# A change to a kernel

A Trainium2 kernel in raw Bass. Each change is traced through the code before it is run; then its result is given, and at the end why.

## The inputs

From the reference program:

~~~python
kernel_name = 'mk_xattn_ffn_d1_seqx_r2_a9c83a'
_drawn_inputs = setup_inputs
def setup_inputs(seed: int=0):
    np.random.seed(seed)
    _w = jnp.asarray
    def _rec_inputs():
        import jax
        import jax.numpy as jnp
        _rk = jax.random.key(seed)
        x = -7.109e-05 + 0.9999 * jax.random.normal(jax.random.fold_in(_rk, 1), (8, 224, 2048), jnp.float32)
        _lenS = 224 - jax.random.randint(jax.random.fold_in(_rk, 7), (8,), 0, max(1, 224 // 4) + 1, jnp.int32)
        _lenS2 = 750 - jax.random.randint(jax.random.fold_in(_rk, 8), (8,), 0, max(1, 750 // 4) + 1, jnp.int32)
        _ctx_4096P = jax.random.normal(jax.random.fold_in(_rk, 11), (8, 16, 2048), jnp.float32)
        _ctx_4096c = jax.random.dirichlet(jax.random.fold_in(_rk, 511), 0.3 * jnp.ones((16,), jnp.float32), (8, 750))
        _ctx_4096t = jnp.einsum('bsk,bkd->bsd', _ctx_4096c, _ctx_4096P)
        _ctx_4096t = _ctx_4096t * jax.lax.rsqrt(jnp.mean(jnp.square(_ctx_4096t)) + 1e-12) * 0.953939
        ctx_4096 = -0.00010331 + 0.999899 * (_ctx_4096t + 0.3 * jax.random.normal(jax.random.fold_in(_rk, 611), (8, 750, 2048), jnp.float32))
        return (x, ctx_4096)
    x, ctx_4096 = _rec_inputs()
    def _L0_xattn_setup():
        import jax, jax.numpy as jnp
        import numpy as np
        key = jax.random.key(seed)
        k1, k2 = jax.random.split(key)
        B, Lq, Lk, D = (16, 512, 1024, 2048)
        query = jax.random.normal(k1, (B, Lq, D), dtype=jnp.float32)
        key_t = jax.random.normal(k2, (B, Lk, D), dtype=jnp.float32)
        return {'query': query, 'key': key_t}
    _L0_xattn_all = _L0_xattn_setup()
    _L0_xattn_in = {k: v for k, v in _L0_xattn_all.items() if k in ()}
    del _L0_xattn_all
    def _L0_ffn_setup():
        import jax, jax.numpy as jnp
        import numpy as np
        TOP_K = 2
        SCALING = 32.0 / 64.0
        key = jax.random.key(seed)
        ks = jax.random.split(key, 6)
        Bsz, S, Din, Dout, R, E = (4, 1024, 2048, 2048, 64, 16)
        x = jax.random.normal(ks[0], (Bsz, S, Din), dtype=jnp.float32)
        base_w = jax.random.normal(ks[1], (Dout, Din), dtype=jnp.float32) * 0.02
        base_b = jax.random.normal(ks[2], (Dout,), dtype=jnp.float32) * 0.02
        A = jax.random.normal(ks[3], (R, Din), dtype=jnp.float32) * (1.0 / np.sqrt(Din))
        B = jax.random.normal(ks[4], (E, Dout, R), dtype=jnp.float32) * 0.02
        router_w = jax.random.normal(ks[5], (E, Din), dtype=jnp.float32) * 0.02
        return {'x': x, 'base_w': base_w, 'base_b': base_b, 'A': A, 'B': B, 'router_w': router_w}
    _L0_ffn_all = _L0_ffn_setup()
    _L0_ffn_in = {k: v for k, v in _L0_ffn_all.items() if k in ('base_w', 'base_b', 'A', 'B', 'router_w')}
    del _L0_ffn_all
    return {'x': x, 'ctx_4096': ctx_4096, 'L0_ffn_base_w': _L0_ffn_in['base_w'], 'L0_ffn_base_b': _L0_ffn_in['base_b'], 'L0_ffn_A': _L0_ffn_in['A'], 'L0_ffn_B': _L0_ffn_in['B'], 'L0_ffn_router_w': _L0_ffn_in['router_w']}
def setup_inputs(seed=0):
    import zlib
    import numpy as np
    out = dict(_drawn_inputs(seed))
    spreads = {}
    factors = {'L0_ffn_base_b': 5.508}
    for name, (base, spread) in spreads.items():
        noise = np.random.default_rng([zlib.crc32(name.encode()), seed]).standard_normal(out[name].shape)
        drawn = base * np.exp(spread * noise) if base else spread * noise
        out[name] = jnp.asarray(drawn.astype(out[name].dtype))
    for name, factor in factors.items():
        out[name] = (out[name] * factor).astype(out[name].dtype)
    return out
~~~

## The kernel

This version passes the check below. Parts that the changes do not touch are left out, as marked.

~~~python
from contextlib import ExitStack
import concourse.bass as bass
from concourse import mybir
ALU = mybir.AluOpType
ACT = mybir.ActivationFunctionType
AX = mybir.AxisListType
F32 = mybir.dt.float32
F32R = mybir.dt.float32r
P = 128
BANK = 512
EPS = 1e-5
TOP_EPS = 1e-6
SCALING = 0.5
STATS = 6
def as_f32(ap):
    return ap.bitcast(F32)
def at_least(eng, sem, value):
    if isinstance(value, int) and value <= 0:
        return
# ... lines 20 to 25 stand in the diff
ROUTE_AT = {6: (0, 2), 8: (2, 5), 9: (5, 8), 10: (8, 11), 12: (11, 14), 13: (14, 17), 14: (17, 20), 15: (20, ROUTE)}
def build_identity(pool, ident, sem):
    pool.memset(ident[:, :], 0.0).then_inc(sem, 1)
    pool.wait_ge(sem, 1)
    pool.affine_select(out=ident[:, :], in_=ident[:, :], compare_op=ALU.not_equal, fill=1.0, base=0,
                       pattern=[[-1, P]], channel_multiplier=1).then_inc(sem, 1)
def xattn_ffn_kernel(nc, x, ctx, W, bias, A, Bw, router, out):
    NB, LQ, D = x.shape
    LK = ctx.shape[1]
    R, E = A.shape[0], router.shape[0]
    QT = LQ // 2
    NQ = 2
    KD = D // P
    NT = -(-LK // P)
    FULL = LK // P
    REST = LK - FULL * P
    CH = D // BANK
    RE = R + E
# ... lines 44 to 46 left out
    assert LQ == NQ * QT and D == CH * BANK and RE <= P and G % P == 0
    T = NB * LQ
    TT = T // P
    KB = KG
    KW = W.shape[1] // P
    K = KB + KW
    NC = D // BANK
    OT = BANK // P
    PK = 4
    NP = K // PK
    BP = KB // PK
    RING = 3
    EP = PK * P // R
    WB = 2
    assert T % P == 0 and TT % 2 == 0 and NP % RING == 0 and K % WB == 0 and D == W.shape[0]
    x2_d = nc.dram_tensor("x2_scratch", [T, D], F32).ap()
    xT_d = nc.dram_tensor("xT_scratch", [P, KD, T], F32).ap()
    gT_d = nc.dram_tensor("gT_scratch", [P, KG, T], F32).ap()
    out = out.rearrange("b s d -> (b s) d")
    x_v = x.rearrange("b (q p) d -> b p q d", p=QT)
    x2_v = x2_d.rearrange("(b q p) d -> b p q d", q=NQ, p=QT)
    NX = KD // 4
# ... lines 69 to 81 stand in the diff
    TIMES = {"pre": 1, "first": 1, "mid": NB - 2, "last": 1, "tail": 1}
    assert all(len(jobs) % 2 == 0 for jobs in JOBS.values())
    def number(stage, b, job, kinds):
        of = {name: [j for j in jobs if j[0] in kinds] for name, jobs in JOBS.items()}
        before = 0
        for name in JOBS:
            if name == stage:
                break
            before += TIMES[name] * len(of[name])
        n = of[stage].index(job)
        if stage == "mid":
            return b * len(of["mid"]) + (before - len(of["mid"]) + n)
        return before + n
    def job_no(stage, b, name, n=0):
        return number(stage, b, (name, n), {j[0] for jobs in JOBS.values() for j in jobs})
    def act_no(stage, b, name, n=0):
        return number(stage, b, (name, n), BY_ACT)
    def slot_of(stage, name, n=0):
        return JOBS[stage].index((name, n)) % 2
    with ExitStack() as stack:
        def sb(name, shape, dt=F32, of=stack):
            return of.enter_context(nc.sbuf_tensor(name, shape, dt))
        def sem(name):
            return stack.enter_context(nc.semaphore(name))
        ident = sb("ident", [P, P])
        gated = sb("gated", [QT, NQ, G])
        gT_st = sb("gT_st", [P, KG, LQ])
        hT = sb("hT", [RE, LQ])
        hn = sb("hn", [QT, NQ, RE])
# ... lines 111 to 116 left out
        rs1 = sb("rs1", [QT, NQ])
        rs2 = sb("rs2", [QT, NQ])
        nb1 = sb("nb1", [QT, NQ])
        nb2 = sb("nb2", [QT, NQ])
        mhalf = sb("mhalf", [QT, NQ])
        nmax = sb("nmax", [QT, NQ])
# ... lines 123 to 129 left out
        with ExitStack() as first:
            ctxT_h = sb("ctxT_h", [P, CT, LK], F32R, first)
            ctxT_l = sb("ctxT_l", [P, CT, LK], F32R, first)
            prob = sb("prob", [QT, NQ, NT * P], F32, first)
            xn = sb("xn", [QT, NQ, D], F32, first)
            val_h = sb("val_h", [P, NR, BANK], F32R, first)
            val_l = sb("val_l", [P, NR, BANK], F32R, first)
            eT_h = sb("eT_h", [P, NQ, NT, QT], F32R, first)
            eT_l = sb("eT_l", [P, NQ, NT, QT], F32R, first)
            raw = sb("raw", [P, NT, D], F32, first)
            x2 = sb("x2", [QT, NQ, D], F32, first)
            nT_h = sb("nT_h", [P, KD, LQ], F32R, first)
            nT_l = sb("nT_l", [P, KD, LQ], F32R, first)
            xT_st = sb("xT_st", [P, KD, LQ], F32, first)
            ar_h = sb("ar_h", [P, KD, RE], F32R, first)
            ar_l = sb("ar_l", [P, KD, RE], F32R, first)
# ... lines 146 to 149 left out
        a_l[0] = sb("a_l0", [P, K, P], F32R)
        w_hl = sb("w_hl", [P, K, 2, BANK], F32R)
        a_h[1] = sb("a_h1", [P, K, P], F32R)
        a_l[1] = sb("a_l1", [P, K, P], F32R)
        res = sb("res", [P, 2, BANK])
# ... lines 155 to 162 stand in the diff
        raw_loaded = [sem(f"raw_loaded{c}") for c in range(CH)]
        xn_loaded = sem("xn_loaded")
        xres_loaded = sem("xres_loaded")
        filled = sem("filled")
        high_done = sem("high_done")
        drained = sem("drained")
        score_step = sem("score_step")
        scores_done = sem("scores_done")
        max_ready = sem("max_ready")
        exp_done = sem("exp_done")
# ... lines 173 to 179 left out
        stat1, aggr1, var1, rstd1, bias1 = (sem(f"ln1_{n}") for n in ("stats", "aggr", "var", "rstd", "bias"))
        stat2, aggr2, var2, rstd2, bias2 = (sem(f"ln2_{n}") for n in ("stats", "aggr", "var", "rstd", "bias"))
        ln1_done = sem("ln1_done")
        ln2_done = sem("ln2_done")
        xT_staged = sem("xT_staged")
        xT_stored = sem("xT_stored")
        gT_stored = sem("gT_stored")
# ... lines 187 to 210 left out
        def load_piece(eng, c, p):
            s = p % RING
            if p >= BP:
                cols = slice((p - BP) * PK * P, (p - BP + 1) * PK * P)
                src = W[bass.ds(c * BANK, BANK), cols].rearrange("(o p) i -> p o i", p=P)
                eng.dma_start(piece[:, s, :, :], src).then_inc(piece_loaded[s], 16)
            else:
                for o in range(OT):
                    src = Bw[p * EP:(p + 1) * EP, bass.ds(c * BANK + o * P, P), :].rearrange("e p r -> p e r")
                    dst = piece[:, s, o, :].rearrange("p (e r) -> p e r", e=EP)
                    eng.dma_start(dst, src).then_inc(piece_loaded[s], 16)
# ... lines 222 to 225 left out
        def _(sp):
            def load_raw(b, c):
                cols = slice(c * BANK, (c + 1) * BANK)
                sp.dma_start(raw[:, 0:FULL, cols],
                             ctx[b, 0:FULL * P, cols].rearrange("(t p) d -> p t d", p=P)).then_inc(raw_loaded[c], 16)
                sp.dma_start(raw[0:REST, FULL, cols], ctx[b, FULL * P:LK, cols]).then_inc(raw_loaded[c], 16)
            def one(b, stage):
                last = stage == "last"
                if not last:
                    if stage == "first":
                        sp.wait_ge(filled, job_no("pre", 0, "qT", NX - 1) + 1)
                    else:
                        sp.wait_ge(filled, job_no("mid", b, "ctxT", 0))
                    sp.dma_start(xn[:, :, :], x_v[b + 1]).then_inc(xn_loaded, 16)
                if stage != "first":
                    sp.wait_ge(filled, job_no(stage, b, "x2T", NX - 1) + 1)
                sp.dma_start(x2[:, :, :], x_v[b]).then_inc(xres_loaded, 16)
                for c in range(CH):
# ... lines 244 to 257 stand in the diff
                sp.wait_ge(xT_staged, (b + 1) * NX)
                sp.dma_start(xT_d[:, :, bass.ds(b * LQ, LQ)], xT_st[:, :, :]).then_inc(xT_stored, 16)
            def store_gT(b, drained_gT):
                sp.wait_ge(drained, drained_gT)
                sp.dma_start(gT_d[:, :, bass.ds(b * LQ, LQ)], gT_st[:, :, :]).then_inc(gT_stored, 16)
            def load_tile(c, t):
                g = c * TT + t
                at_least(sp, ag_low, g)
                sp.dma_start(a_raw[:, 0:KB, :], gT_d[:, :, bass.ds(t * P, P)]).then_inc(ag_loaded, 16)
                at_least(sp, ax_low, g)
                sp.dma_start(a_raw[:, KB:K, :], xT_d[:, :, bass.ds(t * P, P)]).then_inc(ax_loaded, 16)
            def load_res(c, t, par, half):
                at_least(sp, out_stored[par], half * 16)
                sp.dma_start(res[:, par, :], x2_d[bass.ds(t * P, P), bass.ds(c * BANK, BANK)]).then_inc(
                    res_loaded[par], 16)
            def load_bias(c):
# ... lines 274 to 282 stand in the diff
            sp.dma_start(an[0:R, :], A).then_inc(ar_loaded, 16)
            sp.dma_start(an[R:RE, :], router).then_inc(ar_loaded, 16)
            sp.wait_ge(consts_ready, 1)
            for c in range(CH):
                load_raw(0, c)
            one(0, "first")
            with sp.Fori(1, NB - 1) as b:
                one(b, "mid")
            one(NB - 1, "last")
            load_bias(0)
            sp.wait_ge(filled, job_no("tail", NB, "hid") + 1)
            load_res(0, 0, 0, 0)
            store_xT(NB - 1)
            load_tile(0, 1)
            load_res(0, 1, 1, 0)
            store_gT(NB - 1, drained_gT=job_no("tail", NB, "gT", NG - 1) + 1)
            sp.wait_ge(xT_stored, NB * 16)
            sp.wait_ge(gT_stored, NB * 16)
# ... lines 301 to 308 stand in the diff
            def take(no):
                at_least(pe, drained, no - 1)
            def scores_of(b, stage):
                job = lambda k: job_no(stage, b, "ctxT", k)
                def transpose_block(k):
                    if k % (KD // CH) == 0:
                        pe.wait_ge(raw_loaded[k // (KD // CH)], b * 32 + 32)
                    take(job(k))
                    slot = slot_of(stage, "ctxT", k)
                    for t in range(NT):
                        rows = P if t < FULL else REST
                        last = pe.transpose(work[:, slot, t * P:t * P + rows],
                                            raw[0:rows, t, k * P:(k + 1) * P], ident[0:rows, 0:rows])
                    last.then_inc(filled, 1)
                transpose_block(0)
                transpose_block(1)
# ... lines 325 to 332 stand in the diff
                        cl = ctxT_l[:, k % CT, lo:hi]
                        pe.matmul(out, qh, ch, start=(k == 0), stop=False)
                        pe.matmul(out, qh, cl, start=False, stop=False)
                        last = pe.matmul(out, ql, ch, start=False, stop=(k == KD - 1))
# ... lines 337 to 342 stand in the diff
                    last.then_inc(score_step, 1)
                for q in range(NQ):
                    for k in (KD - 2, KD - 1):
                        pe.wait_ge(drained, job(k) + 1)
                        last = products(k, q)
                    last.then_inc(scores_done, 1)
            def transpose_rows(stage, b, name, src, n):
                take(job_no(stage, b, name, n))
                slot = slot_of(stage, name, n)
                for i in range(4):
                    k = 4 * n + i
                    for q in range(NQ):
                        at = (i // 2) * BANK + (i % 2) * LQ + q * QT
# ... lines 356 to 374 stand in the diff
                pe.wait_ge(drained, job_no(stage, b, "hid") + 1)
                slot = slot_of(stage, "hN")
                for q in range(NQ):
                    last = pe.transpose(work[0:QT, slot, q * RE:(q + 1) * RE],
                                        hT[:, q * QT:(q + 1) * QT], ident[0:RE, 0:RE])
                last.then_inc(filled, 1)
            def exps_T(stage, b):
                for q in range(NQ):
                    pe.wait_ge(exp_done, b * NQ + q + 1)
                    take(job_no(stage, b, "eT", q))
                    slot = slot_of(stage, "eT", q)
                    for t in range(NT):
                        at = (t // 3) * BANK + (t % 3) * QT
                        last = pe.transpose(work[:, slot, at:at + QT],
                                            prob[:, q, t * P:(t + 1) * P], ident[0:QT, 0:QT])
                    last.then_inc(filled, 1)
            def outputs_of(stage, b):
                pe.wait_ge(drained, job_no(stage, b, "eT", NQ - 1) + 1)
                for e in range(CH * NT):
                    c, t = e // NT, e % NT
                    if stage != "first":
                        if e == HN_AT:
                            hidden_back(stage, b)
                        if e in GT_AT:
                            pe.wait_ge(gated_done, b * NQ)
                            transpose_rows(stage, b, "gT", gated, GT_AT.index(e))
                    if stage != "last" and e in QT_AT:
                        pe.wait_ge(ln1_done, b * NQ + 2 * NQ)
                        transpose_rows(stage, b, "qT", xn, QT_AT.index(e))
                    if t == 0 and c >= 2:
# ... lines 405 to 411 stand in the diff
                        pe.matmul(out, eh, vl, start=False, stop=False)
                        last = pe.matmul(out, el, vh, start=False, stop=(t == NT - 1))
                    last.then_inc(val_used, 1)
# ... lines 415 to 424 stand in the diff
                for n in range(NG):
                    transpose_rows("tail", NB, "gT", gated, n)
            def transpose_weights(c, k):
                p, kk = k // PK, k % PK
                if kk == 0:
                    pe.wait_ge(piece_loaded[p % RING], piece_count(c, p))
                if isinstance(c, int) and c == 0 and k < WB:
                    pe.wait_ge(x2_done, (NB - 1) * (NQ * CH) + NQ * (CH - 1))
                else:
                    pe.wait_ge(w_ready, c * K + k - WB + 1)
                for o in range(OT):
                    last = pe.transpose(wT[:, k % WB, o * P:(o + 1) * P],
                                        piece[:, p % RING, o, kk * P:(kk + 1) * P], ident[:, :])
                last.then_inc(w_filled, 1)
# ... lines 439 to 444 left out
            def block_products(g, k, par):
                if k == KB:
                    pe.wait_ge(ax_low, g + 1)
                o = acc[:, par, :]
                pe.matmul(o, a_h[par][:, k, :], w_hl[:, k, 0, :], start=(k == 0), stop=False)
                pe.matmul(o, a_h[par][:, k, :], w_hl[:, k, 1, :], start=False, stop=False)
                last = pe.matmul(o, a_l[par][:, k, :], w_hl[:, k, 0, :], start=False, stop=(k == K - 1))
                if k == K - 1:
                    last.then_inc(tile_done, 1)
            def tile(g, par):
                start_tile(g)
                for k in range(K):
                    block_products(g, k, par)
            def chunk(c, more, hooks):
                g0 = c * TT
                start_tile(g0)
                for k in range(K):
                    if k in hooks:
                        hooks[k]()
                    if k + WB < K:
                        transpose_weights(c, k + WB)
# ... lines 466 to 468 left out
                with pe.Fori(1, TT // 2 - 1) as i:
                    tile(g0 + i * 2, 0)
                    tile(g0 + i * 2 + 1, 1)
                tile(g0 + TT - 2, 0)
                start_tile(g0 + TT - 1)
                for k in range(K):
                    block_products(g0 + TT - 1, k, 1)
# ... lines 476 to 479 left out
            an = gated[0:RE, :, :].rearrange("p q g -> p (q g)")
            for n in range(2):
                for i in range(8):
                    k = 8 * n + i
                    at = (i // 4) * BANK + (i % 4) * RE
                    last = pe.transpose(work[:, n, at:at + RE], an[:, k * P:(k + 1) * P], ident[0:RE, 0:RE])
                last.then_inc(filled, 1)
            pe.wait_ge(ln1_done, NQ)
            for n in range(NX):
                transpose_rows("pre", 0, "qT", xn, n)
            one(0, "first")
            with pe.Fori(1, NB - 1) as b:
                one(b, "mid")
            one(NB - 1, "last")
            transpose_weights(0, 0)
            transpose_weights(0, 1)
            chunk(0, True, {
                X2T_AT: lambda: x2T_of("tail", NB, NB - 1, x2),
                HID_AT: lambda: hidden_of("tail", NB),
                HN_TAIL_AT: lambda: hidden_back("tail", NB),
                GT_TAIL_AT: gated_tail,
            })
            with pe.Fori(1, NC - 1) as c:
# ... lines 503 to 505 left out
        def _(act):
            def high(stage, b, name, n, out, cols, width):
                act.wait_ge(filled, job_no(stage, b, name, n) + 1)
                src = work[:, slot_of(stage, name, n), :].rearrange("p (k c) -> p k c", k=cols)[:, :, 0:width]
                act.activation(out, src, ACT.Copy).then_inc(high_done, 1)
            def ctx_high(stage, b, k):
                if k >= CT:
                    act.wait_ge(score_step, b * (KD - 2) + k - CT + 1)
                act.wait_ge(filled, job_no(stage, b, "ctxT", k) + 1)
                act.activation(ctxT_h[:, k % CT, :], work[:, slot_of(stage, "ctxT", k), 0:LK],
                               ACT.Copy).then_inc(high_done, 1)
            def four_blocks(tile, n):
                return tile[:, 4 * n:4 * n + 4, :].rearrange("p (k i) c -> p k (i c)", k=2)
            def normalise(out, tile, q, rstd, bias, sem_done):
                act.activation(out[:, q, :], tile[:, q, :], ACT.Identity, bias=bias[:, q:q + 1],
                               scale=rstd[:, q:q + 1]).then_inc(sem_done, 1)
            def value_high(b, e):
                at_least(act, val_used, b * (CH * NT) + e - NR + 1)
                c, t = e // NT, e % NT
                act.activation(val_h[:, e % NR, :], raw[:, t, c * BANK:(c + 1) * BANK],
# ... lines 526 to 532 stand in the diff
                act.activation(t16[1][:, :, :], t16[0][:, :, :], ACT.Exp).then_inc(rexp_done, 1)
            def one(b, stage):
                for k in range(KD):
                    ctx_high(stage, b, k)
                    if stage != "first" and k in (7, 9):
                        if k == 7:
# ... lines 539 to 558 stand in the diff
                    for p in range(RING):
# ... lines 560 to 565 stand in the diff
                        n = QT_AT.index(e - 3)
                        if stage == "mid" and n == 0:
                            act.wait_ge(xT_staged, b * NX)
                        high(stage, b, "qT", n, four_blocks(nT_h, n), 2, 2 * LQ)
            def weight_high(c, k, after_next):
                act.wait_ge(w_filled, c * K + k + 1)
                act.activation(w_hl[:, k, 0, :], wT[:, k % WB, :], ACT.Copy).then_inc(w_high, 1)
# ... lines 573 to 578 left out
            def split_g(g, par):
                act.wait_ge(ag_loaded, g * 16 + 16)
                act.activation(a_h[par][:, 0:KB, :], a_raw[:, 0:KB, :], ACT.Copy).then_inc(ag_high, 1)
            def split_x(g, par):
                act.wait_ge(ax_loaded, g * 16 + 16)
                act.activation(a_h[par][:, KB:K, :], a_raw[:, KB:K, :], ACT.Copy).then_inc(ax_high, 1)
            def split_high(g, par):
                if not (isinstance(g, int) and g < 2):
                    act.wait_ge(tile_done, g - 1)
                split_g(g, par)
                split_x(g, par)
            def store(c, t, par):
                act.wait_ge(out_ready, c * TT + t + 1)
                act.dma_start(out[bass.ds(t * P, P), bass.ds(c * BANK, BANK)], res[:, par, :]).then_inc(
                    out_stored[par], 16)
            def store_last(c):
                store(c - 1, TT - 1, 1)
            def chunk(c, more, after_next, hooks):
                g0 = c * TT
                for k in range(K):
                    if k in hooks:
                        hooks[k]()
                    if k + WB < K:
                        weight_high(c, k + WB, more)
# ... lines 603 to 605 left out
                with act.Fori(1, TT // 2 - 1) as i:
# ... lines 607 to 610 left out
                split_high(g0 + TT - 1, 1)
                store(c, TT - 2, 0)
                if more:
                    split_high(g0 + TT, 0)
                    weight_high(c + 1, 0, after_next)
                    weight_high(c + 1, 1, after_next)
            for n in range(2):
                high("pre", 0, "arT", n, ar_h[:, 8 * n:8 * n + 8, :].rearrange("p (k i) c -> p k (i c)", k=2), 2, 4 * RE)
            act.wait_ge(bias1, 1)
            for q in range(NQ):
                normalise(xn, xn, q, rs1, nb1, ln1_done)
            for n in range(NX):
                high("pre", 0, "qT", n, four_blocks(nT_h, n), 2, 2 * LQ)
            one(0, "first")
            with act.Fori(1, NB - 1) as b:
                one(b, "mid")
            one(NB - 1, "last")
            def normalise_last():
                act.wait_ge(bias2, NB)
                act.wait_ge(x2_stored, NB * 16)
                for q in range(NQ):
                    normalise(x2, x2, q, rs2, nb2, ln2_done)
            def x2T_last():
                for n in range(NX):
                    high("tail", NB, "x2T", n, four_blocks(nT_h, n), 2, 2 * LQ)
            def over_nT():
                act.wait_ge(xT_staged, NB * NX)
            def split_1():
                act.wait_ge(xT_stored, NB * 16)
# ... lines 640 to 645 left out
            chunk(0, True, True, {4: normalise_last, X2T_AT: x2T_last, NEXT_SPLIT_AT + 1: over_nT,
                                  16: lambda: routing_exp(NB - 1), K - WB: split_1})
            with act.Fori(1, NC - 2) as c:
                chunk(c, True, True, {2: lambda: store_last(c), NEXT_SPLIT_AT: lambda: split_high(c * TT + 1, 1)})
            for c in range(NC - 2, NC):
                chunk(c, c < NC - 1, False,
                      {2: lambda: store_last(c), NEXT_SPLIT_AT: lambda: split_high(c * TT + 1, 1)})
            store(NC - 1, TT - 1, 1)
            for par in range(2):
                act.wait_ge(out_stored[par], NC * (TT // 2) * 16)
        @block.vector
        def _(dve):
            def low(stage, b, name, n, high_part, low_part, cols, width):
                dve.wait_ge(high_done, act_no(stage, b, name, n) + 1)
                src = work[:, slot_of(stage, name, n), :].rearrange("p (k c) -> p k c", k=cols)[:, :, 0:width]
                dve.tensor_tensor(low_part, src, as_f32(high_part), ALU.subtract).then_inc(drained, 1)
            def ctx_low(stage, b, k):
                dve.wait_ge(high_done, act_no(stage, b, "ctxT", k) + 1)
                dve.tensor_tensor(ctxT_l[:, k % CT, :], work[:, slot_of(stage, "ctxT", k), 0:LK],
                                  as_f32(ctxT_h[:, k % CT, :]), ALU.subtract).then_inc(drained, 1)
            def four_blocks(tile, n):
                return tile[:, 4 * n:4 * n + 4, :].rearrange("p (k i) c -> p k (i c)", k=2)
            def value_low(b, e):
                c, t = e // NT, e % NT
                dve.wait_ge(val_high, b * (CH * NT) + e + 1)
                dve.tensor_tensor(val_l[:, e % NR, :], raw[:, t, c * BANK:(c + 1) * BANK],
                                  as_f32(val_h[:, e % NR, :]), ALU.subtract).then_inc(val_ready, 1)
            def stats(tile, st, sem_stat, i):
                q, c = i // CH, i % CH
                dve.bn_stats(st[:, q, c, :], tile[:, q, c * BANK:(c + 1) * BANK]).then_inc(sem_stat, 1)
# ... lines 676 to 680 left out
                dve.tensor_scalar(ve[:, :], mv[:, :, 1], EPS, None, ALU.add).then_inc(sem_var, 1)
            def shift(mv, rs, nb, sem_rstd, sem_bias, n):
                dve.wait_ge(sem_rstd, n + 1)
                dve.scalar_tensor_tensor(nb[:, :], mv[:, :, 0], -1.0, rs[:, :], ALU.mult,
                                         ALU.mult).then_inc(sem_bias, 1)
# ... lines 686 to 692 stand in the diff
                    dve.wait_ge(exp_done, b * NQ + NQ)
                    dve.reciprocal(rinv[:, :], rsum[:, :]).then_inc(rinv_ready, 1)
                    dve.wait_ge(xres_loaded, b * 16 + 16)
                    dve.wait_ge(rinv_ready, b + 1)
# ... lines 697 to 708 stand in the diff
                                work[0:QT, slot_of(stage, "hN"), 0:NQ * RE]).then_inc(drained, 1)
            def wide(v):
                return v.unsqueeze(2).to_broadcast([QT, NQ, E])
            rank_w = rank[:, :].unsqueeze(1).to_broadcast([QT, NQ, E])
            def route_steps(stage, b, of):
                logits = hn[:, :, R:RE]
# ... lines 715 to 717 left out
                return [
                    lambda: v.reduce_max(lmax, logits, AX.X),
                    lambda: v.tensor_tensor(z, logits, wide(lmax), ALU.subtract),
                    lambda: v.reduce_sum(s, ez, AX.X),
                    lambda: v.reciprocal(rs, s),
                    lambda: v.tensor_tensor(p, ez, wide(rs), ALU.mult),
                    lambda: v.reduce_max(m1, p, AX.X),
                    lambda: v.tensor_tensor(eq1, p, wide(m1), ALU.is_equal),
                    lambda: v.tensor_tensor(key1, eq1, rank_w, ALU.mult),
                    lambda: v.reduce_max(k1, key1, AX.X),
                    lambda: v.tensor_tensor(one1, key1, wide(k1), ALU.is_equal),
                    lambda: v.scalar_tensor_tensor(p_rest, one1, -2.0, p, ALU.mult, ALU.add),
                    lambda: v.reduce_max(m2, p_rest, AX.X),
                    lambda: v.tensor_tensor(eq2, p_rest, wide(m2), ALU.is_equal),
                    lambda: v.tensor_tensor(key2, eq2, rank_w, ALU.mult),
                    lambda: v.reduce_max(k2, key2, AX.X),
# ... lines 734 to 741 left out
            def run_route(stage, b, of, lo, hi):
                steps = route_steps(stage, b, of)
                assert len(steps) == ROUTE
                for n in range(lo, hi):
                    if n == 0:
                        dve.wait_ge(drained, job_no(stage, b, "hN") + 1)
                    else:
                        dve.wait_ge(route, of * ROUTE + n)
                    if n == 2:
                        dve.wait_ge(rexp_done, of + 1)
                    steps[n]().then_inc(route, 1)
            def gated_T(stage, b, of, n):
                if n == 0:
                    at_least(dve, gT_stored, of * 16)
                dve.wait_ge(filled, job_no(stage, b, "gT", n) + 1)
                src = work[:, slot_of(stage, "gT", n), :].rearrange("p (k c) -> p k c", k=2)[:, :, 0:2 * LQ]
# ... lines 758 to 763 stand in the diff
                        if k == 0:
                            dve.wait_ge(x2_done, b * (NQ * CH))
                        stats(x2, st2, stat2, 2 * k)
                        stats(x2, st2, stat2, 2 * k + 1)
                        if k == 3:
                            dve.wait_ge(stat2, b * (NQ * CH))
                    if old and k == 4:
                        aggregate(st2, mv2, aggr2)
                        variance(mv2, ve2, aggr2, var2, b - 1)
                    if old and k == 5:
                        shift(mv2, rs2, nb2, rstd2, bias2, b - 1)
                    if new and 6 <= k < 10:
                        if k == 6:
                            dve.wait_ge(xn_loaded, b * 16 + 32)
                        stats(xn, st1, stat1, 2 * (k - 6))
                        stats(xn, st1, stat1, 2 * (k - 6) + 1)
                        if k == 9:
                            dve.wait_ge(stat1, b * (NQ * CH) + 2 * NQ * CH)
                    if new and k == 10:
                        aggregate(st1, mv1, aggr1)
                        variance(mv1, ve1, aggr1, var1, b + 1)
                    if new and k == 11:
# ... lines 786 to 795 stand in the diff
                if old:
                    hidden_out(stage, b)
                for e in range(NR, CH * NT):
                    value_low(b, e)
                    c, t = e // NT, e % NT
                    if old and e == HN_AT + 3:
                        hidden_back(stage, b)
                    if old and e in ROUTE_AT:
                        run_route(stage, b, b - 1, *ROUTE_AT[e])
                    if new and e - 3 in QT_AT:
                        n = QT_AT.index(e - 3)
                        low(stage, b, "qT", n, four_blocks(nT_h, n), four_blocks(nT_l, n), 2, 2 * LQ)
                    if old and e - 3 in GT_AT:
                        gated_T(stage, b, b - 1, GT_AT.index(e - 3))
                    if c >= 1 and t == 3:
                        residual(b, c - 1)
                        if not new:
                            dve.wait_ge(x2_done, b * (NQ * CH) + c * NQ)
                            for q in range(NQ):
                                stats(x2, st2, stat2, q * CH + c - 1)
                residual(b, CH - 1)
            def weight_low(c, k):
                dve.wait_ge(w_high, c * K + k + 1)
                dve.tensor_tensor(w_hl[:, k, 1, :], wT[:, k % WB, :], as_f32(w_hl[:, k, 0, :]),
                                  ALU.subtract).then_inc(w_ready, 1)
            def split_low(g, par):
                dve.wait_ge(ax_high, g + 1)
                dve.tensor_tensor(a_l[par][:, KB:K, :], a_raw[:, KB:K, :], as_f32(a_h[par][:, KB:K, :]),
                                  ALU.subtract).then_inc(ax_low, 1)
            def finish(g, par):
                dve.wait_ge(res_ready, g + 1)
                dve.wait_ge(tile_done, g + 1)
                dve.tensor_tensor(res[:, par, :], acc[:, par, :], res[:, par, :], ALU.add).then_inc(out_ready, 1)
            def chunk(c, more, hooks):
                g0 = c * TT
                for k in range(K):
                    if k in hooks:
                        hooks[k]()
                    if k + WB < K:
                        weight_low(c, k + WB)
# ... lines 836 to 838 left out
                with dve.Fori(1, TT // 2 - 1) as i:
# ... lines 840 to 843 left out
                split_low(g0 + TT - 1, 1)
                finish(g0 + TT - 2, 0)
                if more:
                    split_low(g0 + TT, 0)
# ... lines 848 to 850 left out
            dve.memset(prob[:, :, LK:NT * P], 0.0).then_inc(consts_ready, 1)
# ... lines 852 to 854 left out
            for i in range(NQ * CH):
                stats(xn, st1, stat1, i)
# ... lines 857 to 859 left out
            shift(mv1, rs1, nb1, rstd1, bias1, 0)
            for n in range(2):
                eight = lambda tile: tile[:, 8 * n:8 * n + 8, :].rearrange("p (k i) c -> p k (i c)", k=2)
                low("pre", 0, "arT", n, eight(ar_h), eight(ar_l), 2, 4 * RE)
            for n in range(NX):
                low("pre", 0, "qT", n, four_blocks(nT_h, n), four_blocks(nT_l, n), 2, 2 * LQ)
            dve.wait_ge(consts_ready, 2 + E)
            one(0, "first")
            with dve.Fori(1, NB - 1) as b:
                one(b, "mid")
            one(NB - 1, "last")
            def last_stats():
                dve.wait_ge(x2_done, NB * NQ * CH)
                for q in range(NQ):
                    stats(x2, st2, stat2, q * CH + CH - 1)
# ... lines 875 to 877 left out
            def x2T_last():
                for n in range(NX):
                    low("tail", NB, "x2T", n, four_blocks(nT_h, n), four_blocks(nT_l, n), 2, 2 * LQ)
# ... lines 881 to 900 left out
        def _(pool):
# ... lines 902 to 904 left out
            def stage_xT(stage, b, of):
                if not (isinstance(of, int) and of == 0):
                    at_least(pool, xT_stored, of * 16)
                for n in range(NX):
                    pool.wait_ge(drained, job_no(stage, b, "x2T", n) + 1)
# ... lines 910 to 912 left out
            def gate(of):
                pool.wait_ge(route, of * ROUTE + ROUTE)
# ... lines 915 to 923 left out
            def add_bias(c, g, par, half):
                pool.wait_ge(bias_loaded, c * 16 + 16)
                pool.wait_ge(res_loaded[par], half * 16 + 16)
                pool.tensor_tensor(res[:, par, :], res[:, par, :], bias_b[:, :], ALU.add).then_inc(res_ready, 1)
# ... lines 928 to 930 left out
            def pair(c, i):
                for par in range(2):
                    tile(c, c * TT + i * 2 + par, par, c * (TT // 2) + i)
# ... lines 934 to 977 left out
~~~

## The check

Each version is built for the chip and then run in the instruction-level simulator with its race detector on. The run must end, and the outputs must be finite and agree with the reference within bounds. A version can fail by a data race, a semaphore race, a deadlock, NaN or inf, wrong values, a read of memory that it has not written, or a refusal by the build. The simulator fills memory that was never written with NaN and refuses most reads of bytes that still belong to an earlier tile.

## Change 1, to the kernel above

~~~diff
--- before.py
+++ after.py
@@ -20,6 +20,7 @@
     eng.wait_ge(sem, value)
 ROUTE = 22
 HN_AT = 2
+LN1_AT = (4, 6)
 QT_AT = (8, 10, 12, 14)
 GT_AT = (18, 20)
 ROUTE_EXP_AT = 7
@@ -69,13 +70,16 @@
     NG = KG // 4
     def group(name, n):
         return [(name, i) for i in range(n)]
-    BEFORE = group("ctxT", KD)
+    X2T_AFTER = (KD - 3, KD - 2, KD - 1)
+    BEFORE = [j for k in range(KD) for j in [("ctxT", k)] +
+              ([("x2T", X2T_AFTER.index(k))] if k in X2T_AFTER else [])] + [("x2T", NX - 1)]
+    HID_EARLY = KD - 4
     OLD = [("hid", 0), ("hN", 0)]
     JOBS = {
         "pre": group("arT", 2) + group("qT", NX),
-        "first": BEFORE + group("eT", NQ) + group("qT", NX),
-        "mid": BEFORE + group("x2T", NX) + group("eT", NQ) + OLD + group("qT", NX) + group("gT", NG),
-        "last": BEFORE + group("x2T", NX) + group("eT", NQ) + OLD + group("gT", NG),
+        "first": group("ctxT", KD) + group("eT", NQ) + group("qT", NX),
+        "mid": BEFORE + group("eT", NQ) + OLD + group("qT", NX) + group("gT", NG),
+        "last": BEFORE + group("eT", NQ) + OLD + group("gT", NG),
         "tail": group("x2T", NX) + OLD + group("gT", NG),
     }
     BY_ACT = ("arT", "qT", "ctxT", "x2T", "eT")
@@ -155,8 +159,14 @@
         bias_b = sb("bias_b", [P, BANK])
         scores = stack.enter_context(nc.psum_tensor("scores", [P, NQ, 2 * BANK], F32))
         work = stack.enter_context(nc.psum_tensor("work", [P, 2, 2 * BANK], F32))
-        acc = scores[:, 1, :].rearrange("p (i c) -> p i c", i=2)
-        wT = scores[:, 0, :].rearrange("p (i c) -> p i c", i=WB)
+        CUT = LK - 2 * P
+        S_OFF = BANK - CUT
+        all_scores = lambda q: scores[0:QT, q, S_OFF:S_OFF + LK]
+        hid_place = lambda stage: (work[0:RE, slot_of(stage, "hid"), 0:LQ] if stage == "tail"
+                                   else scores[0:RE, 0, 0:LQ])
+        assert 0 <= S_OFF < BANK
+        acc = scores[:, 0, :].rearrange("p (i c) -> p i c", i=2)
+        wT = scores[:, 1, :].rearrange("p (i c) -> p i c", i=WB)
         ident_ready = sem("ident_ready")
         consts_ready = sem("consts_ready")
         ar_loaded = sem("ar_loaded")
@@ -244,14 +254,14 @@
                     if not last:
                         sp.wait_ge(val_ready, b * (CH * NT) + (c + 1) * NT)
                         load_raw(b + 1, c)
+                    if last and c == 0:
+                        sp.wait_ge(xT_stored, (NB - 2) * 16)
+                        sp.wait_ge(gT_stored, (NB - 2) * 16)
+                        load_tile(0, 0)
                     if stage != "first" and c == 0:
                         store_xT(b - 1)
                 if stage != "first":
                     store_gT(b - 1, drained_gT=job_no(stage, b, "gT", NG - 1) + 1)
-                if last:
-                    sp.wait_ge(xT_stored, (NB - 1) * 16)
-                    sp.wait_ge(gT_stored, (NB - 1) * 16)
-                    load_tile(0, 0)
                 sp.wait_ge(x2_done, (b + 1) * (NQ * CH))
                 sp.dma_start(x2_v[b], x2[:, :, :]).then_inc(x2_stored, 16)
             def store_xT(b):
@@ -274,9 +284,11 @@
                 at_least(sp, res_ready, c * TT)
                 sp.dma_start(bias_b[:, :], bias[bass.ds(c * BANK, BANK)].unsqueeze(0).to_broadcast([P, BANK])
                              ).then_inc(bias_loaded, 16)
-            def pair(c, i):
+            def pair(c, i, with_bias=False):
                 for par in range(2):
                     load_tile(c, i * 2 + par)
+                    if with_bias and par == 0:
+                        load_bias(c)
                     load_res(c, i * 2 + par, par, c * (TT // 2) + i)
             sp.dma_start(xn[:, :, :], x_v[0]).then_inc(xn_loaded, 16)
             an = gated[0:RE, :, :].rearrange("p q g -> p (q g)")
@@ -301,8 +313,8 @@
             with sp.Fori(1, TT // 2) as i:
                 pair(0, i)
             with sp.Fori(1, NC) as c:
-                load_bias(c)
-                with sp.Fori(0, TT // 2) as i:
+                pair(c, 0, with_bias=True)
+                with sp.Fori(1, TT // 2) as i:
                     pair(c, i)
         @block.tensor
         def _(pe):
@@ -325,8 +337,8 @@
                 if stage != "first":
                     pe.wait_ge(x2_done, b * (NQ * CH))
                 def products(k, q):
-                    for lo, hi in ((0, BANK), (BANK, LK)):
-                        out = scores[0:QT, q, lo:hi]
+                    for lo, hi in ((0, CUT), (CUT, LK)):
+                        out = all_scores(q)[:, lo:hi]
                         qh = nT_h[:, k, q * QT:(q + 1) * QT]
                         ql = nT_l[:, k, q * QT:(q + 1) * QT]
                         ch = ctxT_h[:, k % CT, lo:hi]
@@ -337,6 +349,8 @@
                     return last
                 for k in range(KD - 2):
                     transpose_block(k + 2)
+                    if stage != "first" and k + 2 in X2T_AFTER:
+                        x2T_of(stage, b, b - 1, x2, (X2T_AFTER.index(k + 2),))
                     pe.wait_ge(drained, job(k) + 1)
                     for q in range(NQ):
                         last = products(k, q)
@@ -356,19 +370,23 @@
                         last = pe.transpose(work[:, slot, at:at + QT],
                                             src[:, q, k * P:(k + 1) * P], ident[0:QT, 0:QT])
                 last.then_inc(filled, 1)
-            def hidden_of(stage, b):
-                take(job_no(stage, b, "hid"))
-                out = work[0:RE, slot_of(stage, "hid"), 0:LQ]
-                for k in range(KD):
+            def hidden_of(stage, b, lo=0, hi=KD):
+                if stage == "tail":
+                    take(job_no(stage, b, "hid"))
+                else:
+                    pe.wait_ge(exp_done, b * NQ + 1)
+                out = hid_place(stage)
+                for k in range(lo, hi):
                     if k % 4 == 0:
                         pe.wait_ge(drained, job_no(stage, b, "x2T", k // 4) + 1)
                     pe.matmul(out, ar_h[:, k, :], nT_h[:, k, :], start=(k == 0), stop=False)
                     pe.matmul(out, ar_h[:, k, :], nT_l[:, k, :], start=False, stop=False)
                     last = pe.matmul(out, ar_l[:, k, :], nT_h[:, k, :], start=False, stop=(k == KD - 1))
-                last.then_inc(filled, 1)
-            def x2T_of(stage, b, of, src):
+                if hi == KD:
+                    last.then_inc(filled, 1)
+            def x2T_of(stage, b, of, src, groups=range(NX)):
                 pe.wait_ge(ln2_done, (of + 1) * NQ)
-                for n in range(NX):
+                for n in groups:
                     transpose_rows(stage, b, "x2T", src, n)
             def hidden_back(stage, b):
                 take(job_no(stage, b, "hN"))
@@ -405,7 +423,7 @@
                         pe.wait_ge(x2_done, b * (NQ * CH) + NQ * (c - 1))
                     pe.wait_ge(val_ready, b * (CH * NT) + e + 1)
                     for q in range(NQ):
-                        out = scores[0:QT, c % 2, q * BANK:(q + 1) * BANK]
+                        out = scores[0:QT, (c + 1) % 2, q * BANK:(q + 1) * BANK]
                         eh, el = eT_h[:, q, t, :], eT_l[:, q, t, :]
                         vh, vl = val_h[:, e % NR, :], val_l[:, e % NR, :]
                         pe.matmul(out, eh, vh, start=(t == 0), stop=False)
@@ -415,10 +433,11 @@
             def one(b, stage):
                 scores_of(b, stage)
                 if stage != "first":
-                    x2T_of(stage, b, b - 1, x2)
+                    x2T_of(stage, b, b - 1, x2, (NX - 1,))
+                    hidden_of(stage, b, 0, HID_EARLY)
                 exps_T(stage, b)
                 if stage != "first":
-                    hidden_of(stage, b)
+                    hidden_of(stage, b, HID_EARLY, KD)
                 outputs_of(stage, b)
             def gated_tail():
                 pe.wait_ge(gated_done, NB * NQ)
@@ -526,7 +545,7 @@
                                ACT.Copy).then_inc(val_high, 1)
             def exponentials(b, q):
                 act.wait_ge(max_ready, b * NQ + q + 1)
-                act.activation(prob[:, q, 0:LK], scores[0:QT, q, 0:LK], ACT.Exp, bias=nmax[:, q:q + 1],
+                act.activation(prob[:, q, 0:LK], all_scores(q), ACT.Exp, bias=nmax[:, q:q + 1],
                                scale=1.0, accum_out=rsum[:, q:q + 1]).then_inc(exp_done, 1)
             def routing_exp(of):
                 act.wait_ge(route, of * ROUTE + 2)
@@ -539,20 +558,15 @@
                             act.wait_ge(bias2, b)
                             act.wait_ge(x2_stored, b * 16)
                         normalise(x2, x2, (k - 7) // 2, rs2, nb2, ln2_done)
+                    if stage != "first" and k in X2T_AFTER:
+                        n = X2T_AFTER.index(k)
+                        high(stage, b, "x2T", n, four_blocks(nT_h, n), 2, 2 * LQ)
                     if k in (5, 8, 10, 11):
                         value_high(b, (5, 8, 10, 11).index(k))
-                    if stage != "last" and k in (12, 14):
-                        if k == 12:
-                            act.wait_ge(bias1, b + 2)
-                        normalise(xn, xn, (k - 12) // 2, rs1, nb1, ln1_done)
-                x2T_high = lambda n: high(stage, b, "x2T", n, four_blocks(nT_h, n), 2, 2 * LQ)
                 exponentials(b, 0)
                 if stage != "first":
-                    x2T_high(0)
+                    high(stage, b, "x2T", NX - 1, four_blocks(nT_h, NX - 1), 2, 2 * LQ)
                 exponentials(b, 1)
-                if stage != "first":
-                    for n in range(1, NX):
-                        x2T_high(n)
                 for q in range(NQ):
                     high(stage, b, "eT", q, eT_h[:, q, :, :].rearrange("p (k i) c -> p k (i c)", k=2), 2, 3 * QT)
                 if stage == "last":
@@ -560,6 +574,10 @@
                         load_piece(act, 0, p)
                 for e in range(NR, CH * NT):
                     value_high(b, e)
+                    if stage != "last" and e in LN1_AT:
+                        if e == LN1_AT[0]:
+                            act.wait_ge(bias1, b + 2)
+                        normalise(xn, xn, LN1_AT.index(e), rs1, nb1, ln1_done)
                     if stage != "first" and e == ROUTE_EXP_AT:
                         routing_exp(b - 1)
                     if stage != "last" and e - 3 in QT_AT:
@@ -686,7 +704,7 @@
             def row_max(b):
                 for q in range(NQ):
                     dve.wait_ge(scores_done, b * NQ + q + 1)
-                    dve.reduce_max(nmax[:, q:q + 1], scores[0:QT, q, 0:LK], AX.X,
+                    dve.reduce_max(nmax[:, q:q + 1], all_scores(q), AX.X,
                                    negate=True).then_inc(max_ready, 1)
             def residual(b, c):
                 if c == 0:
@@ -697,12 +715,12 @@
                 dve.wait_ge(val_used, b * (CH * NT) + (c + 1) * NT)
                 for q in range(NQ):
                     cols = slice(c * BANK, (c + 1) * BANK)
-                    dve.scalar_tensor_tensor(x2[:, q, cols], scores[0:QT, c % 2, q * BANK:(q + 1) * BANK],
+                    dve.scalar_tensor_tensor(x2[:, q, cols], scores[0:QT, (c + 1) % 2, q * BANK:(q + 1) * BANK],
                                              rinv[:, q:q + 1], x2[:, q, cols], ALU.mult,
                                              ALU.add).then_inc(x2_done, 1)
             def hidden_out(stage, b):
                 dve.wait_ge(filled, job_no(stage, b, "hid") + 1)
-                dve.tensor_copy(hT[:, :], work[0:RE, slot_of(stage, "hid"), 0:LQ]).then_inc(drained, 1)
+                dve.tensor_copy(hT[:, :], hid_place(stage)).then_inc(drained, 1)
             def hidden_back(stage, b):
                 dve.wait_ge(filled, job_no(stage, b, "hN") + 1)
                 dve.tensor_copy(hn[:, :, :].rearrange("p q r -> p (q r)"),
@@ -758,6 +776,7 @@
                 dve.tensor_copy(four_blocks(gT_st, n), src).then_inc(drained, 1)
             def one(b, stage):
                 old, new = stage != "first", stage != "last"
+                x2T_low = lambda n: low(stage, b, "x2T", n, four_blocks(nT_h, n), four_blocks(nT_l, n), 2, 2 * LQ)
                 for k in range(KD):
                     ctx_low(stage, b, k)
                     if old and k < 4:
@@ -786,10 +805,11 @@
                         shift(mv1, rs1, nb1, rstd1, bias1, b + 1)
                     if k in (11, 12, 13, 14):
                         value_low(b, k - 11)
+                    if old and k in X2T_AFTER:
+                        x2T_low(X2T_AFTER.index(k))
                 row_max(b)
                 if old:
-                    for n in range(NX):
-                        low(stage, b, "x2T", n, four_blocks(nT_h, n), four_blocks(nT_l, n), 2, 2 * LQ)
+                    x2T_low(NX - 1)
                 for q in range(NQ):
                     three = lambda tile: tile[:, q, :, :].rearrange("p (k i) c -> p k (i c)", k=2)
                     low(stage, b, "eT", q, three(eT_h), three(eT_l), 2, 3 * QT)
~~~

### Trace

1. The hunks, in order.
- `LN1_AT = (4, 6)`: new index into the value loop.
- `JOBS`: in mid and last, x2T 0..2 follow ctxT 13, 14, 15 and x2T 3 comes after; job numbers and `work` slots change.
- `CUT`, `S_OFF`, `all_scores`, `hid_place`; `acc` and `wT` swap halves of `scores`.
- SP: `load_tile(0, 0)` moves up to `c == 0` of the last batch, with waits at `(NB - 2) * 16`; `load_bias` moves inside `pair`.
- PE: `products` writes a shifted window; `x2T_of` is called inside the k loop; `hidden_of` is split at `HID_EARLY` and goes to `scores[0:RE, 0, 0:LQ]`; outputs use `(c + 1) % 2`.
- ACT: `high` of x2T 0..2 into `nT_h` moves into the ctx loop; `normalise(xn...)` moves to the value loop.
- DVE: `row_max`, `residual`, `hidden_out` follow the new addresses; `x2T_low` into `nT_l` moves into the ctx loop.

2. Numbers. NB=8, LQ=224, QT=112, KD=16, NX=4, LK=750, NT=6, CH=4, RE=80, KG=8, NG=2. CUT=494, S_OFF=18, so the window is columns 18..768 of a 1024-column half: (0,494) fills columns 18..512, one bank, and (494,750) fills 512..768, the next bank. Each matmul stays within one bank. X2T_AFTER=(13,14,15), HID_EARLY=12.

3. Job order in mid: ctxT0..13 at index 0..13, x2T0=14, ctxT14=15, x2T1=16, ctxT15=17, x2T2=18, x2T3=19, eT=20,21, hid=22, hN=23, qT=24..27, gT=28,29. The count is 30; last has 26; both even. Offsets: pre 6 and first 22 give before=28, so mid job number is 30b-2+n. For b=1: ctxT13=41, x2T0=42, ctxT14=43, x2T1=44, ctxT15=45, x2T2=46, x2T3=47.

4. Does PE increment `filled` in that order? At k=11: `transpose_block(13)`, then x2T0; k=12: ctxT14, x2T1; k=13: ctxT15, x2T2; after the scores, x2T3, then eT0, eT1, then hid at `hi == KD`. This equals the list. ACT takes ctx13, x2T0, ctx14, x2T1, ctx15, x2T2, exp0, x2T3, exp1, eT; DVE drains in the same order. The counters agree.

5. Does the early x2T write over `nT_h` blocks that the score matmuls still read? `nT_h`/`nT_l` hold the queries: `qh = nT_h[:, k, q * QT:(q + 1) * QT]` in `products(k, q)`. `high(stage, b, "x2T", n, four_blocks(nT_h, n), ...)` writes blocks 4n..4n+3 after `act.wait_ge(filled, job_no + 1)`.
- n=0, blocks 0..3, b=1: waits `filled` >= 43, raised by the last x2T0 transpose in trip k=11. Products 0..3 were issued in trips 0..3. The Trainium skill, PSUM — Partial Sum Buffer, states that matmuls start and complete in program order. ACT has also passed `score_step >= b*14 + k - CT + 1` in `ctx_high(13)`. Ordered.
- n=1, blocks 4..7: transposes in trip k=12, after products 4..7. Ordered the same way.
- n=2, blocks 8..11: transposes in trip k=13, ahead of products(13) and behind products(11) from trip 11. Products 8..11 have completed when `filled` reaches 47.
- n=3, blocks 12..15: transposes follow the final `products(k, q)` for k=14, 15, and ACT does this after `exponentials(b, 0)`.
The `nT_l` writes wait on `high_done` for the same job and so inherit each order. No query block is overwritten before use.

6. `take` and the `work` slots. x2T0 (job 42, slot 0) waits `drained` >= 41, i.e. job 40 (ctxT12, slot 0) drained. ctxT14 (43, slot 1) waits >= 42, ctxT13 drained. Alternation holds. Is there a cycle? ctx_high(k) needs `score_step` for products(k-CT). At trip 12, x2T1 (44) needs x2T0 drained, which needs ctx_high(13) and `filled` 43, both from trip 11 or earlier for CT >= 3. ctxT15 in trip 13 needs ctxT14 drained; ctx_high(14) needs products(14-CT), issued before trip 13 for CT >= 2. In trip 11, x2T0 needs ctxT12 drained, needing products(12-CT) from before trip 11: CT >= 2, the same demand as the existing `take` of ctxT14 one trip later tightened by one. CT is in left-out lines. With transposes running two ahead, `ctx_high(k)` is not needed until trip k, and x2T2 in trip 13 takes only `drained` >= 45 (ctxT14). However DVE's x2T1 drain is needed by x2T2's take: job 46 waits >= 45, job 44 drained, behind ctx_low(14) only. No cycle for CT >= 2. `ln2_done >= b*NQ` comes from ACT at k=7 and 9, ahead of these.

7. hid in `scores[0:80, 0, 0:224]`, bank 0. The first matmul waits `exp_done >= b*2+1`, so the exp read of half 0 is complete, and `max_ready` before it covers `row_max` q=0. Exp q=1 and row_max q=1 read half 1, other banks. Blocks 0..11 wait `drained` for x2T0..2, blocks 12..15 for x2T3. The eT transposes between the two parts write `work`, other banks, so the open group's written-bits survive. eT0 (job 48) takes >= 47; eT1 takes >= 48, x2T3 drained, which precedes on DVE without needing eT.

8. Who next writes bank 0? Outputs c=0 go to half 1, c=1 to half 0 at e=6. `hidden_out` reads bank 0 on DVE; `hidden_back` at e=HN_AT=2 has `pe.wait_ge(drained, job_no(stage, b, "hid") + 1)`, ahead of e=6. Half 1 at e=0: `pe.wait_ge(drained, eT1 + 1)` follows `exp_done` for both q. hN (slot 1) takes eT1 drained. For c>=2 the `x2_done` wait covers residual c-2, the same half. The next scores wait `x2_done >= b*8`.

9. The tail swap. `wT` is now half 1, last used by c=2; `pe.wait_ge(x2_done, 7*8 + 6)` covers residuals 0..2. `acc` is half 0, used by c=3, matching the earlier arrangement mirrored; `start_tile` is left out, so its guard is not visible.

10. `load_tile(0, 0)` in the last batch. It reads tokens 0..127, batch 0, stored long before; the waits at 96 cover six stores, and no seventh has been issued, since `store_xT(6)` follows and `store_gT(6)` comes later. The value 96 is thus met by exactly those DMAs. The destination `a_raw` is allocated in left-out lines 146 to 149, after the `first` stack closes, so it may share bytes with `ctxT_h`, `ctxT_l`, `prob` or `xn`. At this point SP has passed `filled` for x2T3, after all score matmuls; with `last`, no `val_ready` wait applies. `prob` is still to be written by exp and read by the eT transposes. Whether `a_raw` reaches `prob` cannot be formed from the printed lines.

11. `load_bias(c)` after `load_tile(c, 0)`: it keeps `res_ready >= c*TT`; Pool's `add_bias` waits `bias_loaded`. `load_tile` needs only earlier splits. Closed by those waits.

12. `normalise(xn)` at e=4, 6 keeps `bias1 >= b+2`; PE's qT at e=8 waits `ln1_done >= b*2+4`. ACT reaches e=6 with `val_used` for e-NR, below 8. The `xn` reload waits `filled >= job_no("mid", b, "ctxT", 0)`, unchanged. The `x2` reload still waits on x2T3 filled, the last reader on PE.

13. Weighing. No printed line shows a fault. The riskiest new access is the `nT_h` blocks 8..11 write at n=2, closed by `act.wait_ge(filled, job_no(stage, b, name, n) + 1)` behind products(11). The open points are the placement of `a_raw` and `start_tile`, both in unprinted lines; a race there is possible, not shown. The forecast is a pass.

Verdict before the run: it passes the check (chance of passing: 66 in 100).

### Result

The version passed the check.

## Why change 1 passed

A near version failed with a data race:

~~~text
PsumBankConflict: PSUM bank conflict (core 0): DVE READ(scores) and the earlier PE WRITE(scores) both use PSUM bank 3, partitions 0-31, and nothing orders them: the earlier instruction is PE instruction #856 and engine DVE is only synchronized with PE instructions through #836.
Prior Instruction I-1377 :  PE Matmult out=[dt.float32@scores_set+1792:[[2048, 80], [1, 224]]] in=[dt.float32r@nT_h_set+672:[[3584, 128], [1, 224]], dt.float32r@ar_l_set+240:[[1280, 128], [1, 80]]] start_tensor_calc=False stop_tensor_calc=False tile_size=(128, 128) tile_position=(0, 0) 
[cut]
~~~

From that version to this one:

~~~diff
--- before.py
+++ after.py
@@ -163,10 +163,9 @@
         S_OFF = BANK - CUT
         all_scores = lambda q: scores[0:QT, q, S_OFF:S_OFF + LK]
-        hid_at = slice(S_OFF + LK, S_OFF + LK + LQ)
         hid_place = lambda stage: (work[0:RE, slot_of(stage, "hid"), 0:LQ] if stage == "tail"
-                                   else scores[0:RE, 1, hid_at])
-        assert S_OFF >= 0 and S_OFF + LK + LQ <= 2 * BANK
-        acc = scores[:, 1, :].rearrange("p (i c) -> p i c", i=2)
-        wT = scores[:, 0, :].rearrange("p (i c) -> p i c", i=WB)
+                                   else scores[0:RE, 0, 0:LQ])
+        assert 0 <= S_OFF < BANK
+        acc = scores[:, 0, :].rearrange("p (i c) -> p i c", i=2)
+        wT = scores[:, 1, :].rearrange("p (i c) -> p i c", i=WB)
         ident_ready = sem("ident_ready")
         consts_ready = sem("consts_ready")
@@ -375,4 +374,6 @@
                 if stage == "tail":
                     take(job_no(stage, b, "hid"))
+                else:
+                    pe.wait_ge(exp_done, b * NQ + 1)
                 out = hid_place(stage)
                 for k in range(lo, hi):
@@ -423,5 +424,5 @@
                     pe.wait_ge(val_ready, b * (CH * NT) + e + 1)
                     for q in range(NQ):
-                        out = scores[0:QT, c % 2, q * BANK:(q + 1) * BANK]
+                        out = scores[0:QT, (c + 1) % 2, q * BANK:(q + 1) * BANK]
                         eh, el = eT_h[:, q, t, :], eT_l[:, q, t, :]
                         vh, vl = val_h[:, e % NR, :], val_l[:, e % NR, :]
@@ -715,5 +716,5 @@
                 for q in range(NQ):
                     cols = slice(c * BANK, (c + 1) * BANK)
-                    dve.scalar_tensor_tensor(x2[:, q, cols], scores[0:QT, c % 2, q * BANK:(q + 1) * BANK],
+                    dve.scalar_tensor_tensor(x2[:, q, cols], scores[0:QT, (c + 1) % 2, q * BANK:(q + 1) * BANK],
                                              rinv[:, q:q + 1], x2[:, q, cols], ALU.mult,
                                              ALU.add).then_inc(x2_done, 1)
~~~

The weak point is the first part of `hidden_of`, which now writes `scores` while the softmax still reads it. The rule is from the Trainium skill, PSUM — Partial Sum Buffer: two engines on one bank × quadrant collide even at disjoint columns, so guards go by bank.

The near version put hid at `scores[0:RE, 1, hid_at]`, columns 768..992. That is offset 1024 + 768 = 1792 in the message, in bank 3, which also holds the last 256 score columns of q=1. The named matmul is k=3 (672 = 3·224, 240 = 3·80). The 20 PE instructions from #836 to #856 fit 8 x2T transposes plus 12 hid matmuls, and the printed PE instructions up to the last score matmul of batch 1 add up to 48 (pre) + 476 (first) + 312 = 836, so #836 is that matmul and the reader is `row_max` for q=1, which waits only on `scores_done`. The `drained` waits for x2T 0..2 are met before `row_max`, so nothing ordered the pair.

This version moves hid to `scores[0:RE, 0, 0:LQ]`, bank 0, away from q=1's banks 2 and 3. `pe.wait_ge(exp_done, b * NQ + 1)` holds the write until the q=0 exp has finished, and that exp waits on `max_ready`, so the q=0 `row_max` has finished too. Bank 0 without that wait was not run. The pass is the simulator's only.

On a chip. No chip run of this version is shown, and a pass in the simulator leaves that open.

The trace in hindsight. Step 7 decided it, with the bank-0 placement and the `exp_done` wait. Step 13 ranked the `nT_h` write riskiest; the near run broke at the hid bank instead.

Step 6 is false three times. "`drained` >= 45 (ctxT14)": that count means job 44, x2T1, as its next sentence corrects; ctxT14 is job 43. "`ctx_high(k)` is not needed until trip k": x2T0 needs `ctx_high(12)` in trip 11, ctxT14 needs `ctx_high(13)` in trip 12, ctxT15 needs `ctx_high(14)` in trip 13. "behind ctx_low(14) only": `value_low(b, k - 11)` at k=14 also stands ahead of the x2T1 drain on DVE; it waits on a `val_high` count that ACT raises at k=11, so it closes no cycle. The "CT >= 3" given for x2T1 is more than needed, since `ctx_high(13)` needs products(11) at CT = 2. The bound CT >= 2 stands.

Steps 6 (CT), 9 (`start_tile`), 10 (`a_raw` placement) and 12 (NR) rested on left-out lines. The run met no deadlock or race there, which settles them for the simulator only.

To carry over. When a matmul output moves into spare columns of a PSUM tensor that other engines are still reading, work out its bank and check that every reader of that bank, not only of those columns, is ordered against the first matmul by a semaphore.
